# A change to a kernel

A Trainium2 kernel in raw Bass. Each change is traced through the code before it is run; then its result is given, and at the end why.

## The inputs

From the reference program:

~~~python
kernel_name = 'mk_adaln_d1_jaxref_r8_17d791'
~~~

The reference program's inputs, by name, type and shape:

~~~text
L0_attn_hidden: float32 [8, 256, 256]
L0_attn_W_pack: float32 [256, 4096]
L0_attn_W_o: float32 [2048, 256]
L0_attn_conv_k: float32 [8, 2]
L0_attn_conv_v: float32 [8, 2]
L0_ffn_w_norm: float32 [256]
L0_ffn_w_router: float32 [256, 32]
L0_ffn_w_gate: float32 [32, 256, 176]
L0_ffn_w_up: float32 [32, 256, 176]
L0_ffn_w_down: float32 [32, 176, 256]
L0_ffn_sw_gate: float32 [256, 704]
L0_ffn_sw_up: float32 [256, 704]
L0_ffn_sw_down: float32 [704, 256]
L0_ffn_w_shared_gate: float32 [256, 1]
L0_c: float32 [8, 256]
L0_wmod: float32 [256, 1536]
~~~

## The kernel

This version passes the check below. Parts that the changes do not touch are left out, as marked.

~~~python
from contextlib import ExitStack
import concourse.bass as bass
from concourse import mybir
F32 = mybir.dt.float32
F32R = mybir.dt.float32r
I32 = mybir.dt.int32
ALU = mybir.AluOpType
ACT = mybir.ActivationFunctionType
AXX = mybir.AxisListType.X
PN = 128
B, S, H = 8, 256, 256
HC = H // PN
NH, NKV, HD = 16, 8, 128
E, TOPK, F, CAP = 32, 4, 176, 128
FH = F // 2
FS = 704
FT = -(-FS // PN)
NPAIR = B // 2
LAST = NPAIR - 1
TOK = 2 * S
TT = TOK // PN
GROUPS = NKV
UNITS = 4 * GROUPS
ROPES = 3 * GROUPS
# ... lines 25 to 31 stand in the diff
SKIP = 2 * E * CAP
RING = 8
HALF = RING // 2
FREE = 1
LCOL = 64
def adaln_block(nc, x, w_pack, w_o, conv_k, conv_v, w_norm, w_router, w_gate, w_up, w_down, sw_gate, sw_up,
                sw_down, w_sgate, c_in, wmod, cos_t, sin_t, mask_t, ident_t, tri_t, ebase_t, out):
    ctx = ExitStack()
    with ctx:
        def sb(name, shape, dt=F32, where=ctx):
            return where.enter_context(nc.sbuf_tensor(name, shape, dt))
# ... lines 43 to 48 left out
        xnt_d = nc.dram_tensor("xn_transposed", [NPAIR, PN, 2, HC, TOK], F32, kind="Internal").ap()
# ... lines 50 to 60 left out
        scT = sb("scT", [PN, HC, B])
        wr = sb("wr", [PN, HC, E + 2])
        wr_hi = sb("wr_hi", [PN, HC, E + 2], F32R)
        wr_lo = sb("wr_lo", [PN, HC, E + 2], F32R)
        gidx = sb("gidx", [PN, NPAIR, TT * TOPK], I32)
        wsel = sb("wsel", [PN, NPAIR, TT * TOPK])
        sgate = sb("sgate", [PN, NPAIR, TT])
        carry = sb("carry", [PN, 2, E])
        att = ExitStack()
        hT_hi = sb("hT_hi", [PN, HC, TOK], F32R, att)
        hT_lo = sb("hT_lo", [PN, HC, TOK], F32R, att)
        qsw = sb("qsw", [PN, 2, TOK], F32, att)
        qr = sb("qr", [PN, 2, 2, TOK], F32, att)
        kr = sb("kr", [PN, TOK], F32, att)
        k0 = sb("k0", [PN, 2, S + 1], F32, att)
        v0 = sb("v0", [PN, 2, S + 1], F32, att)
        kc = sb("kc", [PN, 2, TOK], F32, att)
        vT = sb("vT", [PN, TOK], F32, att)
# ... lines 79 to 81 left out
        vN = sb("vN", [PN, 2, TOK], F32, att)
        rows8 = ExitStack()
# ... lines 84 to 87 left out
        rows8.close()
# ... lines 89 to 98 left out
        mods = ExitStack()
        wm = sb("wm", [PN, HC, 6 * H], F32, mods)
        mod = sb("mod", [B, 6 * H], F32, mods)
        mods.close()
        xnT_hi = sb("xnT_hi", [PN, HC, TOK], F32R, att)
        xnT_lo = sb("xnT_lo", [PN, HC, TOK], F32R, att)
# ... lines 105 to 120 left out
        before_eq = ExitStack()
        zz2 = sb("zz2", [PN, TT, E + TOPK], F32, before_eq)
        kept = sb("kept", [PN, TT, E], F32, before_eq)
        before_eq.close()
        eq = sb("eq", [PN, TT, TOPK, E], F32, att)
        raws = ExitStack()
        wraw = sb("wraw", [PN, HC, QKV], F32, raws)
        raws.close()
        outs = ExitStack()
        oT = sb("oT", [PN, NH, TOK], F32, outs)
        proj_w = ExitStack()
        w_hi = sb("w_hi", [PN, HC, QKV], F32R, proj_w)
        w_lo = sb("w_lo", [PN, HC, QKV], F32R, proj_w)
        proj_w.close()
        exps = ExitStack()
# ... lines 136 to 151 stand in the diff
        gat = sb("gat", [PN, TT, TOPK, H])
        gball = sb("gball", [PN, B, H])
        bas = sb("bas", [PN, 2, H])
        acc = sb("acc", [PN, 2, H])
# ... lines 156 to 168 left out
        XB = bank("XB")
# ... lines 170 to 173 left out
        st_mod, st_zero, st_base, st_xnt, st_scat = sem("st_mod"), sem("st_zero"), sem("st_base"), sem("st_xnt"), sem("st_scat")
# ... lines 175 to 182 left out
        pj_ps, pj_act, pj_dve, t2_done, rope_done, k0_done, kc_done, vt_ps, vn_done = (
            sem(n) for n in ("pj_ps", "pj_act", "pj_dve", "t2_done", "rope_done", "k0_done", "kc_done", "vt_ps", "vn_done"))
        sc_ps, sneg_done, exp_done, rinv_done, norm_done, pt_ps, pt_done, pv_ps, ot_done = (
            sem(n) for n in ("sc_ps", "sneg_done", "exp_done", "rinv_done", "norm_done", "pt_ps", "pt_done", "pv_ps", "ot_done"))
        y_ps, yg_done, x1_done, var2, std2_done, xh2_done, h2_done, rms_done, xn_done, base_done = (
            sem(n) for n in ("y_ps", "yg_done", "x1_done", "var2", "std2_done", "xh2_done", "h2_done", "rms_done", "xn_done", "base_done"))
        xnt_ps, xnt_hi_done, xnt_lo_done, lg_ps, z_done, ex_done, chosen_done, pos_ps, pos_used, route_done, wsel_done = (
            sem(n) for n in ("xnt_ps", "xnt_hi_done", "xnt_lo_done", "lg_ps", "z_done", "ex_done", "chosen_done", "pos_ps", "pos_used", "route_done", "wsel_done"))
# ... lines 191 to 195 left out
        ld_sw, ld_swd, ld_gb = sem("ld_sw"), sem("ld_swd"), sem("ld_gb")
        ld_xs = sem("ld_xs")
# ... lines 198 to 200 left out
        sw_hi_done, sw_lo_done, sh_ps, sg2_done, hs_done, dn_ps, shrow_done, acc_done, fin_done, acc_own = (
            sem(n) for n in ("sw_hi_done", "sw_lo_done", "sh_ps", "sg2_done", "hs_done", "dn_ps", "shrow_done", "acc_done", "fin_done", "acc_own"))
# ... lines 203 to 218 left out
        def x_pair(p):
            return x[bass.ds(p * TOK, TOK), :].rearrange("(t p) h -> p t h", p=PN)
# ... lines 221 to 229 left out
        def later(n):
            return not isinstance(n, int) or n > 0
        block = ctx.enter_context(nc.Block())
        @block.sync
        def _(sp):
            sp.dma_start(c_sb[:, :], c_in).then_inc(ld_c, 16)
            sp.dma_start(ident[:, :], ident_t).then_inc(ld_c, 16)
            sp.dma_start(wm[:, :, :], wmod.rearrange("(c p) n -> p c n", p=PN)).then_inc(ld_wm, 16)
            sp.dma_start(xin[:, :, :], x_pair(0)).then_inc(ld_xin, 16)
            for j in W_ORDER:
                sp.dma_start(wraw[:, :, j * WC:(j + 1) * WC],
                             w_pack.rearrange("(c p) n -> p c n", p=PN)[:, :, j * WC:(j + 1) * WC]).then_inc(ld_w[j], 16)
            sp.wait_ge(mod_done, 1)
            sp.dma_start(mod_d, mod[:, :]).then_inc(st_mod, 16)
            sp.wait_ge(fills, 1)
            sp.dma_start(slots_d.rearrange("(a p) h -> p a h", p=PN),
                         vN[:, 0, 0:H].unsqueeze(1).broadcast_to([PN, E, H])).then_inc(st_zero, 16)
            sp.wait_ge(st_mod, 16)
            def pair_loads(p):
                if later(p):
                    sp.wait_ge(base_done, 2 * p)
                for b in range(2):
                    sp.dma_start(bcm[:, b, :], mod_d[bass.ds(2 * p + b, 1), 2 * H:6 * H].rearrange("a n -> (a n)")
                                 .partition_broadcast(PN)).then_inc(ld_bcm, 16)
                sp.dma_start(xres[:, :, :], x_pair(p)).then_inc(ld_xres, 16)
            def pair_stores(p):
                sp.wait_ge(base_done, 2 * p + 2)
                sp.dma_start(base_d[bass.ds(p * TOK, TOK), :].rearrange("(t p) h -> p t h", p=PN), h2[:, :, :]).then_inc(st_base, 16)
                sp.wait_ge(xnt_hi_done, 2 * p + 2)
                sp.wait_ge(xnt_lo_done, 2 * p + 2)
                for part, src in ((0, xnT_hi), (1, xnT_lo)):
                    sp.dma_start(xnt_d[bass.ds(p, 1), :, part, :, :].rearrange("a p c s -> (a p) c s"),
                                 src[:, :, :].bitcast(F32)).then_inc(st_xnt, 16)
            def next_x(p):
                sp.wait_ge(ht_ps, p)
                sp.dma_start(xin[:, :, :], x_pair(p)).then_inc(ld_xin, 16)
            pair_loads(0)
            next_x(1)
            with sp.Fori(0, NPAIR - 2) as p:
# ... lines 269 to 271 left out
            pair_stores(NPAIR - 2)
            pair_loads(NPAIR - 1)
            def expert_weights(e, i):
                two = slice(2 * i, 2 * i + 2)
                for dst, src in ((wgu[:, two, :, 0:F], w_gate), (wgu[:, two, :, F:2 * F], w_up)):
                    sp.dma_start(dst.rearrange("p e c f -> p (e c) f"),
                                 src[bass.ds(e, 2), :, :].rearrange("a (c p) f -> p (a c) f", p=PN)).then_inc(ld_e[i], 16)
# ... lines 279 to 289 stand in the diff
            def slot_rows(e, i):
                sp.dma_start(xe[:, 2 * i:2 * i + 2, :], slots_d[bass.ds(e * CAP, 2 * CAP), :].rearrange("(a p) h -> p a h", p=PN))\
                  .then_inc(ld_xe[i], 16)
            sp.wait_ge(st_base, 16 * NPAIR + FREE)
            sp.wait_ge(st_scat, 16 * (NPAIR + 1) * TT * TOPK)
            for i in range(HALF):
                slot_rows(2 * i, i)
            sp.dma_start(gball[:, :, :], mod_d[:, 5 * H:6 * H].partition_broadcast(PN)).then_inc(ld_gb, 16)
            def residual(tile, par):
                sp.dma_start(bas[:, par, :], rows(base_d, tile * PN)).then_inc(ld_bas[par], 16)
            for j in range(2):
                residual(j, j)
            with sp.Fori(1, E // RING) as r:
                for i in range(HALF):
                    sp.wait_ge(ye_ps, RING * r + (2 * i + 2 - RING))
                    slot_rows(RING * r + 2 * i, i)
                    expert_weights(RING * r + 2 * i, i)
            for tile in range(NPAIR * TT):
                sp.wait_ge(fin_done, tile + 1)
                sp.dma_start(rows(out, tile * PN), fin[:, tile % 2, :]).then_inc(st_out[tile % 2], 16)
                if tile + 2 < NPAIR * TT:
                    residual(tile + 2, tile % 2)
            for par in range(2):
                sp.wait_ge(st_out[par], 16 * NPAIR * TT // 2 + FREE)
        @block.scalar
        def _(act):
            for dst, src in ((cosT[:, :], cos_t), (sinT[:, :], sin_t), (mask[:, :], mask_t), (tri[:, :], tri_t),
# ... lines 317 to 319 left out
                act.dma_start(dst, src).then_inc(ld_const, 16)
# ... lines 321 to 326 left out
            def prepare_norm(p):
                act.wait_ge(var1, p + 1)
                act.activation(std1[:, 0, :], mv1[:, :, 1], ACT.Sqrt, bias=LN_EPS).then_inc(std1_done, 1)
            def prepare_h(p, own):
                act.wait_ge(ht_ps, p + 1)
                act.wait_ge(modt_done, 1)
                if later(p):
                    act.wait_ge(rope_done, ROPES * p)
                for c in range(HC):
# ... lines 336 to 340 left out
                if later(p):
                    act.wait_ge(pj_ps, UNITS * p)
                act.activation(hT_hi[:, :, :], qsw[:, :, :], ACT.Copy).then_inc(h_hi_done, 1)
            def project(p, m):
# ... lines 345 to 347 left out
                if r == 2:
                    if m >= 4 or later(p):
# ... lines 350 to 354 left out
                if rope >= 2 or later(p):
# ... lines 356 to 359 left out
            def k_tap(p, g):
                if g >= 1 or later(p):
                    act.wait_ge(kc_done, GROUPS * p + g)
# ... lines 363 to 365 left out
            def exps_of(p, n):
# ... lines 367 to 369 left out
                for j, (a, z) in enumerate(((0, PN), (PN, 3 * PN))):
# ... lines 371 to 373 left out
            def v_rows(p, g):
                act.wait_ge(vt_ps, GROUPS * p + (g + 1))
                act.activation(vN[:, g % 2, :], XB[:, :], ACT.Copy).then_inc(vn_done, 1)
            def head_out(p, n):
                g, h, b = n // 4, (n % 4) // 2, n % 2
                act.wait_ge(pv_ps, UNITS * p + (n + 1))
                if n == 0 and later(p):
                    act.wait_ge(y_ps, TT * p)
# ... lines 382 to 401 left out
            prepare_norm(0)
            for n, j in enumerate(W_ORDER):
# ... lines 404 to 412 left out
            first_group(0)
            act.wait_ge(st_zero, 16)
            act.wait_ge(w_lo_done, 8)
# ... lines 416 to 422 stand in the diff
                act.activation(std2[:, 0, :], mv2[:, :, 1], ACT.Sqrt, bias=LN_EPS).then_inc(std2_done, 1)
            def post_rms(p, own):
                act.wait_ge(h2_done, 2 * p + 2)
# ... lines 426 to 430 left out
            def post_xnt(p, b):
                act.wait_ge(xnt_ps, 2 * p + (b + 1))
                if b == 0:
                    act.wait_ge(st_xnt, 32 * p + FREE)
                    act.wait_ge(lg_ps, p + FREE)
                act.activation(xnT_hi[:, :, b * S:(b + 1) * S], XB[:, :].rearrange("p (c s) -> p c s", c=HC), ACT.Copy)\
                   .then_inc(xnt_hi_done, 1)
# ... lines 438 to 441 left out
            for n in range(EARLY):
                slot(0, n)
            with act.Fori(0, LAST) as p:
                own = Chain(act, act_own, ACT_PRE + ACT_ROUND * p)
                late_units(p)
                prepare_h(p + 1, own)
# ... lines 448 to 460 stand in the diff
            late_units(LAST)
            def shared_inputs(q):
                for dst, part in ((xs_hi, 0), (xs_lo, 1)):
                    act.dma_start(dst[:, :, :].bitcast(F32), xnt_d[bass.ds(q, 1), :, part, :, :].rearrange("a p c s -> (a p) c s"))\
                       .then_inc(ld_xs, 16)
            def silu_of(q, f):
                fw = min(PN, FS - f * PN)
                act.wait_ge(sh_ps, FT * q + (f + 1))
                if f >= 2 or later(q):
                    act.wait_ge(hs_done, FT * q + (f - 1))
                act.activation(sg2[0:fw, f % 2, :], PJ[f % 2][0:fw, :], ACT.Silu).then_inc(sg2_done, 1)
            def shared_rows(q):
                for t in range(TT):
                    act.wait_ge(dn_ps, TT * q + (t + 1))
                    act.activation(shrow[:, bass.ds(TT * q + t, 1), :].rearrange("p a h -> p (a h)"), DN[t % 2][:, 0:H],
                                   ACT.Copy, scale=sgate[:, bass.ds(q, 1), t:t + 1].rearrange("p a t -> p (a t)"))\
                       .then_inc(shrow_done, 1)
            def shared(q, more=True):
                for f in range(FT):
                    silu_of(q, f)
# ... lines 481 to 492 stand in the diff
            post_xnt(LAST, 0)
            silu_of(0, 2)
            post_xnt(LAST, 1)
            silu_of(0, 3)
            post_exp(LAST)
            silu_of(0, 4)
# ... lines 499 to 505 stand in the diff
                    if n - 1 >= 2 or later(base):
                        act.wait_ge(hh_done, base + (n - 2))
                    act.activation(sgl[:, (n - 1) % 2, :], SC[(n - 1) % 2][:, 0:F], ACT.Silu).then_inc(sgl_done, 1)
                if lo <= n - 2 < hi:
                    act.wait_ge(hh_ps, base + (n - 1))
                    if n - 2 >= 2 or later(base):
# ... lines 512 to 518 left out
            for n in range(RING):
                expert_slot(0, n)
            with act.Fori(1, E // RING) as r:
                for n in range(RING):
# ... lines 523 to 529 stand in the diff
            for start in (route_done, lg_ps, st_xnt, st_base, st_out[0], st_out[1]):
                pool.sem_inc(start, FREE)
            pool.memset(vN[:, :, :], 0.0).then_inc(fills, 1)
            pool.memset(wr[:, :, :], 0.0).then_inc(fills, 1)
# ... lines 534 to 560 left out
            def of_rows(b, part):
                return bcm[:, b, part * H:(part + 1) * H].unsqueeze(1).broadcast_to([PN, 2, H])
            def post_h2(p, b, step, own):
                h = h2[:, 2 * b:2 * b + 2, :]
                if step == 0:
                    pool.wait_ge(xh2_done, p + 1)
                    own(pool.tensor_tensor(h, h, of_rows(b, 2), ALU.mult))
                else:
                    pool.tensor_tensor(h, h, of_rows(b, 1), ALU.add).then_inc(h2_done, 1)
            def post_base(p, b, step, own):
                h = h2[:, 2 * b:2 * b + 2, :]
                if step == 0:
                    pool.wait_ge(xn_done, p + 1)
                    own(pool.tensor_tensor(h, h, of_rows(b, 3), ALU.mult))
                else:
                    pool.tensor_tensor(h, h, xres[:, 2 * b:2 * b + 2, :], ALU.add).then_inc(base_done, 1)
            def late_units(p):
                for n in range(EARLY, UNITS):
                    if n + 4 < UNITS:
                        rope(p, n + 4)
                    if n == EARLY:
                        pool.wait_ge(route_done, p + FREE)
                        met(pool)
                    scatter(n - EARLY)
                for c in range(UNITS - EARLY, TT * TOPK):
                    scatter(c)
            for n in range(EARLY):
# ... lines 588 to 594 left out
            with pool.Fori(0, LAST) as p:
# ... lines 596 to 598 left out
                rope(p + 1, 1)
                pool.wait_ge(ld_xres, 16 * (p + 1))
                post_x1(p, 0)
                rope(p + 1, 3)
# ... lines 603 to 612 stand in the diff
            pool.wait_ge(ld_xres, 16 * NPAIR)
            for b in range(2):
                post_x1(LAST, b)
            for n in range(4):
                post_h2(LAST, n // 2, n % 2, own)
            for n in range(4):
                post_base(LAST, n // 2, n % 2, own)
            pool.wait_ge(route_done, NPAIR + FREE)
# ... lines 621 to 624 left out
            for q in range(NPAIR):
# ... lines 626 to 633 left out
        def _(dve):
            pre = Chain(dve, dve_own)
            dve.wait_ge(sct_ps, 1)
            dve.tensor_copy(scT[:, :, :], PT[0][:, 0:HC * B].rearrange("p (c b) -> p c b", b=B)).then_inc(sct_done, 1)
            dve.wait_ge(mod_ps, 1)
            for j, bk in enumerate((PJ[0], PJ[1], SC[0])):
                pre(dve.tensor_copy(mod[:, j * 512:(j + 1) * 512], bk[0:B, :]))
            for part in (1, 4):
                pre(dve.tensor_scalar(mod[:, part * H:(part + 1) * H], mod[:, part * H:(part + 1) * H], 1.0, None, ALU.add))
            for part in (2, 5):
                gate = mod[:, part * H:(part + 1) * H]
                pre(dve.scalar_tensor_tensor(gabs[:, :], gate, -1.0, gate, ALU.mult, ALU.max))
                pre(dve.tensor_scalar(gabs[:, :], gabs[:, :], 0.25, None, ALU.max))
                pre(dve.tensor_scalar(gsgn[:, :], gate, 0.0, 2.0, ALU.is_ge, ALU.mult))
                pre(dve.scalar_tensor_tensor(gate, gsgn[:, :], -1.0, gabs[:, :], ALU.add, ALU.mult))
# ... lines 649 to 655 stand in the diff
                own(last, plain=True)
# ... lines 657 to 662 stand in the diff
                    last = dve.tensor_scalar(xin[:, t, :], xin[:, t, :], mv1[:, t, 0:1], std1[:, 1, t:t + 1],
                                             ALU.subtract, ALU.mult)
                last.then_inc(xhat_done, 1)
            def prepare_lo(p):
                dve.wait_ge(h_hi_done, p + 1)
                dve.tensor_tensor(hT_lo[:, :, :], qsw[:, :, :], hT_hi[:, :, :].bitcast(F32), ALU.subtract).then_inc(h_lo_done, 1)
            def project(p, m):
                g, r = m // 4, m % 4
                dve.wait_ge(pj_act, UNITS * p + (m + 1))
                if r == 2:
                    if g >= 1 or later(p):
                        dve.wait_ge(vt_ps, GROUPS * p + g)
# ... lines 675 to 678 left out
            def k_conv(p, g):
                dve.wait_ge(k0_done, GROUPS * p + (g + 1))
# ... lines 681 to 688 left out
            def scores(p, n):
# ... lines 690 to 693 left out
                for j, (a, z) in enumerate(((0, PN), (PN, 3 * PN))):
# ... lines 695 to 698 left out
            def normalise(p, n):
# ... lines 700 to 702 left out
                for j, (a, z) in enumerate(((0, PN), (PN, 3 * PN))):
# ... lines 704 to 710 left out
            def slot(p, n):
# ... lines 712 to 716 left out
                if m < UNITS:
                    project(p, m)
                if m < UNITS and m % 4 == 2:
# ... lines 720 to 725 stand in the diff
                dve.tensor_tensor(w_lo[:, :, j * WC:(j + 1) * WC], wraw[:, :, j * WC:(j + 1) * WC],
                                  w_hi[:, :, j * WC:(j + 1) * WC].bitcast(F32), ALU.subtract).then_inc(w_lo_done, 1)
                if n == 0:
                    prepare_lo(0)
            dve.wait_ge(wr_hi_done, 1)
            dve.tensor_tensor(wr_lo[:, :, :], wr[:, :, :], wr_hi[:, :, :].bitcast(F32), ALU.subtract).then_inc(wr_lo_done, 1)
# ... lines 732 to 734 left out
            dve.wait_ge(st_mod, 16)
            pre(dve.memset(zz[:, :, E:E + TOPK], SENTINEL))
            assert pre.n == DVE_PRE, pre.n
# ... lines 738 to 743 stand in the diff
                if b == 0:
                    dve.wait_ge(ld_bcm, 32 * (p + 1))
                dve.wait_ge(y_ps, TT * p + (2 * b + 2))
# ... lines 747 to 756 left out
            def post_xhat(p, own):
                dve.wait_ge(std2_done, p + 1)
                own(dve.reciprocal(std2[:, 1, :], std2[:, 0, :]))
                dve.wait_ge(st_base, 16 * p + FREE)
                for t in range(TT):
                    last = dve.tensor_scalar(h2[:, t, :], xres[:, t, :], mv2[:, t, 0:1], std2[:, 1, t:t + 1],
                                             ALU.subtract, ALU.mult)
# ... lines 764 to 770 left out
                last.then_inc(xn_done, 1)
            def post_xnt(p, b):
                dve.wait_ge(xnt_hi_done, 2 * p + (b + 1))
# ... lines 774 to 785 stand in the diff
                    last = dve.max(top8[:, t, :], zz[:, t, :])
                own(last, plain=True)
                for t in range(TT):
                    last = dve.match_replace(zz2[:, t, :], top8[:, t, :], zz[:, t, :], TAKEN)
                own(last)
                dve.tensor_scalar(chosen[:, :, :], zz2[:, :, 0:E], TAKEN / 2, None, ALU.is_lt).then_inc(chosen_done, 1)
            def post_probs(p, own):
                dve.wait_ge(ex_done, p + 1)
                own(dve.tensor_reduce(red[:, 1, :], ex[:, :, :], AXX, ALU.add))
                own(dve.reciprocal(red[:, 3, :], red[:, 1, :]))
# ... lines 796 to 802 stand in the diff
                dve.tensor_tensor(key[:, :, :], pos, ebase[:, :].unsqueeze(1).broadcast_to([PN, TT, E]), ALU.add).then_inc(pos_used, 1)
# ... lines 804 to 809 stand in the diff
                own(dve.tensor_scalar(late[:, :, :], key8[:, :, 0:TOPK], 0.0, float(SKIP), ALU.is_equal, ALU.mult))
                dve.scalar_tensor_tensor(sidx[:, :].rearrange("p (t k) -> p t k", k=TOPK), key8[:, :, 0:TOPK], -1.0,
                                         late[:, :, :], ALU.add, ALU.add).then_inc(route_done, 1)
# ... lines 813 to 823 left out
            for n in range(EARLY):
                slot(0, n)
            with dve.Fori(0, LAST) as p:
                own = Chain(dve, dve_own, DVE_PRE + DVE_ROUND * p)
                late_units(p, own)
                prepare_lo(p + 1)
                post_gate(p, 0)
                first_group(p + 1)
# ... lines 832 to 862 stand in the diff
                if f == 0 and later(q):
                    dve.wait_ge(dn_ps, TT * q)
                dve.tensor_tensor(hs[0:fw, f, :], SC[f % 2][0:fw, :], sg2[0:fw, f % 2, :], ALU.mult).then_inc(hs_done, 1)
            post_xn(LAST, own)
            hidden(0, 0)
            hidden(0, 1)
            post_xnt(LAST, 0)
# ... lines 870 to 883 stand in the diff
                    if n >= 2 or later(base):
                        dve.wait_ge(gu_ps, base + (n - 1))
                    dve.tensor_copy(xeT[:, n % 2, :], PJ[n % 2][:, 0:H]).then_inc(xe_done, 1)
                if lo <= n - 1 < hi:
                    dve.wait_ge(sgl_done, base + n)
                    if n - 1 >= 2 or later(base):
# ... lines 890 to 892 left out
                if lo <= n - 3 < hi:
                    dve.wait_ge(ye_ps, base + (n - 2))
                    pair = (n - 3) // 2
                    if pair >= 2 or later(base):
# ... lines 897 to 899 left out
            def combine(q, t):
                own = Chain(dve, acc_own, TOPK * (TT * q + t))
                dve.wait_ge(shrow_done, TT * q + (t + 1))
                dve.wait_ge(ld_gat[t], 16 * TOPK * (q + 1))
                before = shrow[:, bass.ds(TT * q + t, 1), :].rearrange("p a h -> p (a h)")
                for k in range(TOPK):
                    own(dve.scalar_tensor_tensor(
                        acc[:, t % 2, :], gat[:, t, k, :],
                        wsel[:, bass.ds(q, 1), t * TOPK + k:t * TOPK + k + 1].rearrange("p a t -> p (a t)"),
                        before, ALU.mult, ALU.add))
                    before = acc[:, t % 2, :]
                dve.wait_ge(st_out[t % 2], 8 * TT * q + 16 * (t // 2) + FREE)
                dve.tensor_tensor(fin[:, t % 2, :], acc[:, t % 2, :],
                                  gball[:, bass.ds(2 * q + t // 2, 1), :].rearrange("p a h -> p (a h)"),
                                  ALU.mult).then_inc(acc_done, 1)
                dve.wait_ge(acc_done, TT * q + (t + 1))
                dve.wait_ge(ld_bas[t % 2], 8 * TT * q + 16 * (t // 2 + 1))
                dve.tensor_tensor(fin[:, t % 2, :], fin[:, t % 2, :], bas[:, t % 2, :], ALU.add).then_inc(fin_done, 1)
            for n in range(RING):
                expert_slot(0, n)
            with dve.Fori(1, E // RING) as r:
                for n in range(RING):
                    expert_slot(RING * r, n, lo=-RING)
# ... lines 923 to 937 stand in the diff
                (w1, w2), (x1, x2) = hi_lo
                steps = [(c, a, b_) for c in range(pieces) for a, b_ in ((w1, x1), (w1, x2), (w2, x1))]
                for n, (c, a, b_) in enumerate(steps):
# ... lines 941 to 943 left out
            for c in range(HC):
# ... lines 945 to 948 left out
            for j, bk in enumerate((PJ[0], PJ[1], SC[0])):
                for c in range(HC):
                    last = pe.matmul(bk[0:B, :], scT[:, c, :], wm[:, c, j * 512:(j + 1) * 512], start=(c == 0), stop=(c == HC - 1))
# ... lines 952 to 957 left out
            def prepare_t(p):
                pe.wait_ge(xhat_done, p + 1)
                for c in range(HC):
# ... lines 961 to 963 left out
            def project(p, m):
# ... lines 965 to 969 left out
                if m >= 2 or later(p):
                    pe.wait_ge(pj_act, UNITS * p + (m - 1))
                    pe.wait_ge(pj_dve, UNITS * p + (m - 1))
                halves(PJ[m % 2][:, :], HC,
                       ((lambda c: w_hi[:, c, cols], lambda c: w_lo[:, c, cols]),
                        (lambda c: hT_hi[:, c, :], lambda c: hT_lo[:, c, :]))).then_inc(pj_ps, 1)
            def scores(p, n):
                g, h, b = n // 4, (n % 4) // 2, n % 2
                if n < 2 and later(p):
# ... lines 979 to 981 left out
                if n % 4 == 0:
                    pe.wait_ge(kc_done, GROUPS * p + (g + 1))
# ... lines 984 to 987 left out
                pe.matmul(SC[n % 2][:, 0:PN], q[:, 0:PN], k[:, 0:PN], start=True, stop=True)
                pe.matmul(SC[n % 2][:, PN:3 * PN], q[:, PN:S], k, start=True, stop=True).then_inc(sc_ps, 1)
            def v_transpose(p, g):
# ... lines 991 to 999 stand in the diff
                last.then_inc(vt_ps, 1)
            def p_transpose(p, n):
                pe.wait_ge(norm_done, UNITS * p + (n + 1))
# ... lines 1003 to 1007 left out
            def weighted_v(p, n):
# ... lines 1009 to 1012 left out
                if n % 4 == 0:
                    pe.wait_ge(vn_done, GROUPS * p + (g + 1))
# ... lines 1015 to 1021 left out
                    pe.wait_ge(w_lo_done, m + 1)
                project(0, m)
            pe.wait_ge(w_lo_done, 8)
            pe.wait_ge(ld_wo, 16)
# ... lines 1026 to 1034 stand in the diff
                        v_transpose(p, n // 4)
                if T_LAG <= n < UNITS + T_LAG:
                    p_transpose(p, n - T_LAG)
                if n >= PV_LAG:
                    weighted_v(p, n - PV_LAG)
            def late_units(p):
                for n in range(EARLY, UNITS + PV_LAG):
                    unit(p, n)
                pe.wait_ge(pt_done, UNITS * (p + 1))
            def output(p, t):
# ... lines 1045 to 1049 left out
                last.then_inc(y_ps, 1)
            def post_xnt(p, b):
                if b == 0:
                    pe.wait_ge(xn_done, p + 1)
                else:
                    pe.wait_ge(xnt_lo_done, 2 * p + 1)
                for c in range(HC):
                    for t in range(2):
                        last = pe.transpose(XB[:, c * S + t * PN:c * S + (t + 1) * PN],
                                            xn[:, 2 * b + t, c * PN:(c + 1) * PN], ident[:, :])
                last.then_inc(xnt_ps, 1)
            def post_logits(p):
                pe.wait_ge(xnt_lo_done, 2 * p + 2)
                for t in range(TT):
                    tk = slice(t * PN, (t + 1) * PN)
                    last = halves(XB[:, t * LCOL:t * LCOL + E + 2], HC,
                                  ((lambda c: xnT_hi[:, c, tk], lambda c: xnT_lo[:, c, tk]),
                                   (lambda c: wr_hi[:, c, :], lambda c: wr_lo[:, c, :])))
                last.then_inc(lg_ps, 1)
            def post_prefix(p):
                pe.wait_ge(chosen_done, p + 1)
                if later(p):
                    pe.wait_ge(wsel_done, p)
                pe.wait_ge(ex_done, p + 1)
                for t in range(TT):
                    o = XB[:, 256 + t * E:256 + (t + 1) * E]
                    pe.matmul(o, ones[:, :], carry[:, 0, :], start=True, stop=False)
                    for u in range(t):
                        pe.matmul(o, ones[:, :], chosen[:, u, :], start=False, stop=False)
                    last = pe.matmul(o, tri[:, :], chosen[:, t, :], start=False, stop=True)
                last.then_inc(pos_ps, 1)
            for n in range(EARLY):
                unit(0, n)
            with pe.Fori(0, LAST) as p:
# ... lines 1084 to 1087 left out
                project(p + 1, 0)
                project(p + 1, 1)
                output(p, 2)
                project(p + 1, 2)
# ... lines 1092 to 1111 stand in the diff
            def expert_slot(base, n, rnd, lo=0, hi=10 ** 9):
                if lo <= n < hi:
                    if n % 2 == 0:
                        pe.wait_ge(ld_xe[n // 2], 16 * rnd)
                    if n >= 2 or later(base):
                        pe.wait_ge(xe_done, base + (n - 1))
                    for c in range(HC):
                        last = pe.transpose(PJ[n % 2][:, c * PN:(c + 1) * PN], xe[:, n % RING, c * PN:(c + 1) * PN], ident[:, :])
                    last.then_inc(xe_ps, 1)
                if lo <= n - 1 < hi:
# ... lines 1122 to 1125 left out
                    if e >= 2 or later(base):
                        pe.wait_ge(hh_done, base + (e - 1))
                    for c in range(HC):
                        last = pe.matmul(SC[e % 2][:, 0:2 * F], xeT[:, e % 2, c * PN:(c + 1) * PN], wgu[:, i, c, :],
                                         start=(c == 0), stop=(c == HC - 1))
                    last.then_inc(gu_ps, 1)
                if lo <= n - 2 < hi:
                    e = n - 2
                    pe.wait_ge(hh_done, base + (e + 1))
                    if e >= 2 or later(base):
# ... lines 1136 to 1139 left out
                if lo <= n - 3 < hi:
                    e, i = n - 3, (n - 3) % RING
                    pe.wait_ge(hht_done, base + (e + 1))
                    if e >= 2 or later(base):
# ... lines 1144 to 1149 left out
            def gate_up(q, f):
                if f == 0:
                    pe.wait_ge(ld_xs, 32 * (q + 1))
                fw = min(PN, FS - f * PN)
                if f >= 2 or later(q):
                    pe.wait_ge(hs_done, FT * q + (f - 1))
                for off, bk in ((0, PJ[f % 2]), (FS, SC[f % 2])):
                    cols = slice(off + f * PN, off + f * PN + fw)
                    last = halves(bk[0:fw, :], HC,
                                  ((lambda c: sw_hi[:, c, cols], lambda c: sw_lo[:, c, cols]),
                                   (lambda c: xs_hi[:, c, :], lambda c: xs_lo[:, c, :])))
                last.then_inc(sh_ps, 1)
            def down(q, t):
                if t == 0:
                    pe.wait_ge(hs_done, FT * (q + 1))
                if t >= 2 or later(q):
                    pe.wait_ge(shrow_done, TT * q + (t - 1))
                for f in range(FT):
                    fw = min(PN, FS - f * PN)
                    last = pe.matmul(DN[t % 2][:, 0:H], hs[0:fw, f, t * PN:(t + 1) * PN], swd[0:fw, f, :],
                                     start=(f == 0), stop=(f == FT - 1))
                last.then_inc(dn_ps, 1)
            pe.wait_ge(yg_done, 2 * NPAIR)
            pe.wait_ge(sw_lo_done, 1)
            gate_up(0, 0)
            gate_up(0, 1)
            post_xnt(LAST, 0)
            gate_up(0, 2)
            post_xnt(LAST, 1)
            gate_up(0, 3)
            post_logits(LAST)
            gate_up(0, 4)
            post_prefix(LAST)
            gate_up(0, 5)
# ... lines 1184 to 1195 stand in the diff
                for n in range(RING):
                    expert_slot(RING * r, n, r + 1, lo=-RING)
# ... lines 1198 to 1204 stand in the diff
                    down(q, t)
_INS = ['L0_attn_hidden', 'L0_attn_W_pack', 'L0_attn_W_o', 'L0_attn_conv_k', 'L0_attn_conv_v', 'L0_ffn_w_norm',
        'L0_ffn_w_router', 'L0_ffn_w_gate', 'L0_ffn_w_up', 'L0_ffn_w_down', 'L0_ffn_sw_gate', 'L0_ffn_sw_up',
        'L0_ffn_sw_down', 'L0_ffn_w_shared_gate', 'L0_c', 'L0_wmod']
# ... lines 1209 to 1221 left out
def kernel(**inputs):
# ... lines 1223 to 1229 left out
    for n, a in enumerate(host):
# ... lines 1231 to 1239 left out
~~~

## The check

Each version is built for the chip and then run in the instruction-level simulator with its race detector on. The run must end, and the outputs must be finite and agree with the reference within bounds. A version can fail by a data race, a semaphore race, a deadlock, NaN or inf, wrong values, a read of memory that it has not written, or a refusal by the build. The simulator fills memory that was never written with NaN and refuses most reads of bytes that still belong to an earlier tile.

## Change 1, to the kernel above

~~~diff
--- before.py
+++ after.py
@@ -25,7 +25,7 @@
 QKV = (NH + 2 * NKV) * HD
 LN_EPS, RMS_EPS = 1e-5, 1e-6
 ROPE_OF = {0: 0, 1: 1, 3: 2}
-EARLY = 20
+EARLY = 24
 T_LAG, PV_LAG = 2, 3
 PROB_FLOOR = -87.34
 SENTINEL, TAKEN = 1.0, -1000.0
@@ -136,16 +136,18 @@
         wgu = sb("wgu", [PN, RING, HC, 2 * F], F32, exps)
         wd = sb("wd", [FH, RING, 2, H], F32, exps)
         sw_hi = sb("sw_hi", [PN, HC, 2 * FS], F32R, exps)
+        sw_stack = ExitStack()
+        swraw = sb("swraw", [PN, HC, 2 * FS], F32, sw_stack)
+        sw_stack.close()
         sw_lo = sb("sw_lo", [PN, HC, 2 * FS], F32R, exps)
         exps.close()
         outs.close()
         shar = ExitStack()
-        swraw = sb("swraw", [PN, HC, 2 * FS], F32, shar)
         swd = sb("swd", [PN, FT, H], F32, shar)
-        xs_hi = sb("xs_hi", [PN, HC, TOK], F32R, shar)
-        xs_lo = sb("xs_lo", [PN, HC, TOK], F32R, shar)
         shar.close()
         att.close()
+        xs_hi = sb("xs_hi", [PN, HC, TOK], F32R)
+        xs_lo = sb("xs_lo", [PN, HC, TOK], F32R)
         hs = sb("hs", [PN, FT, TOK])
         sg2 = sb("sg2", [PN, 2, TOK])
         shrow = sb("shrow", [PN, NPAIR * TT, H])
@@ -279,11 +281,14 @@
                 sp.dma_start(wd[:, two, :, :].rearrange("p e c h -> p (e c) h"),
                              w_down[bass.ds(e, 2), :, :].rearrange("a (c p) h -> p (a c) h", p=FH)).then_inc(ld_e[i], 16)
             sp.wait_ge(pj_ps, UNITS * NPAIR)
+            for n, src in enumerate((sw_gate, sw_up)):
+                sp.dma_start(swraw[:, :, n * FS:(n + 1) * FS], src.rearrange("(c p) f -> p c f", p=PN)).then_inc(ld_sw, 16)
+            sp.wait_ge(st_xnt, 32 * LAST + FREE)
+            for dst, part in ((xs_hi, 0), (xs_lo, 1)):
+                sp.dma_start(dst[:, :, :].bitcast(F32), xnt_d[0, :, part, :, :]).then_inc(ld_xs, 16)
             for i in range(HALF):
                 expert_weights(2 * i, i)
             sp.wait_ge(y_ps, TT * NPAIR)
-            for n, src in enumerate((sw_gate, sw_up)):
-                sp.dma_start(swraw[:, :, n * FS:(n + 1) * FS], src.rearrange("(c p) f -> p c f", p=PN)).then_inc(ld_sw, 16)
             sp.dma_start(swd[:, 0:FT - 1, :], sw_down[0:(FT - 1) * PN, :].rearrange("(t p) h -> p t h", p=PN)).then_inc(ld_swd, 16)
             sp.dma_start(swd[0:FS - (FT - 1) * PN, FT - 1, :], sw_down[(FT - 1) * PN:FS, :]).then_inc(ld_swd, 16)
             pair_stores(NPAIR - 1)
@@ -416,7 +421,7 @@
             def late_units(p):
                 for n in range(EARLY, UNITS + PV_LAG):
                     slot(p, n)
-                    if n == UNITS - 2 and p is not LAST:
+                    if n == UNITS - 3 and p is not LAST:
                         prepare_norm(p + 1)
             def post_std(p):
                 act.wait_ge(var2, p + 1)
@@ -448,13 +453,13 @@
                 first_group(p + 1)
                 for n in range(EARLY):
                     slot(p + 1, n)
-                    if n == 1:
+                    if n == 2:
                         post_std(p)
-                    if n == 6:
+                    if n == 8:
                         post_rms(p, own)
-                    if n in (8, 10):
-                        post_xnt(p, (n - 8) // 2)
-                    if n == 14:
+                    if n in (13, 15):
+                        post_xnt(p, (n - 13) // 2)
+                    if n == 18:
                         post_exp(p)
                 assert own.n == ACT_ROUND, own.n
             own = Chain(act, act_own, ACT_PRE + ACT_ROUND * LAST)
@@ -481,12 +486,9 @@
                 if more:
                     shared_inputs(q + 1)
                 shared_rows(q)
-            act.wait_ge(y_ps, TT * NPAIR)
-            act.wait_ge(st_xnt, 32 * LAST + FREE)
-            shared_inputs(0)
-            post_std(LAST)
             act.wait_ge(ld_sw, 32)
             act.activation(sw_hi[:, :, :], swraw[:, :, :], ACT.Copy).then_inc(sw_hi_done, 1)
+            post_std(LAST)
             post_rms(LAST, own)
             silu_of(0, 0)
             silu_of(0, 1)
@@ -499,7 +501,6 @@
             silu_of(0, 5)
             shared_inputs(1)
             shared_rows(0)
-            shared(1)
             def expert_slot(base, n, lo=0, hi=10 ** 9):
                 if lo <= n - 1 < hi:
                     act.wait_ge(gu_ps, base + n)
@@ -523,7 +524,9 @@
                     expert_slot(RING * r, n, lo=-RING)
             for n in range(4):
                 expert_slot(E, n, lo=-RING, hi=0)
-            shared(2)
+            act.wait_ge(st_xnt, 32 * NPAIR + FREE)
+            with act.Fori(1, LAST) as q:
+                shared(q)
             shared(LAST, more=False)
         @block.gpsimd
         def _(pool):
@@ -603,10 +606,10 @@
                 post_x1(p, 1)
                 for n in range(EARLY):
                     rope(p + 1, n + 4)
-                    if 2 <= n < 6:
-                        post_h2(p, (n - 2) // 2, n % 2, own)
-                    if 8 <= n < 12:
-                        post_base(p, (n - 8) // 2, n % 2, own)
+                    if 4 <= n < 8:
+                        post_h2(p, (n - 4) // 2, n % 2, own)
+                    if 12 <= n < 16:
+                        post_base(p, (n - 12) // 2, n % 2, own)
                 assert own.n == POOL_ROUND, own.n
             own = Chain(pool, pool_own, POOL_ROUND * LAST)
             late_units(LAST)
@@ -649,7 +652,7 @@
             dve.tensor_copy(gsgn[:, 0:1], gabs[:, 0:1]).then_inc(mod_done, 1)
             dve.wait_ge(modt_ps, 1)
             dve.tensor_copy(modT[:, :, 0:B], PT[0][:, 64:64 + 4 * B].rearrange("p (k b) -> p k b", b=B)).then_inc(modt_done, 1)
-            def prepare_norm(p, own):
+            def prepare_stats(p, own):
                 dve.wait_ge(ld_xin, 16 * (p + 1))
                 for t in range(TT):
                     last = dve.bn_stats(st1[:, t, :], xin[:, t, :])
@@ -657,6 +660,7 @@
                 for t in range(TT):
                     last = dve.bn_aggr(mv1[:, t, :], st1[:, t, :])
                 last.then_inc(var1, 1)
+            def prepare_norm(p, own):
                 dve.wait_ge(std1_done, p + 1)
                 own(dve.reciprocal(std1[:, 1, :], std1[:, 0, :]))
                 for t in range(TT):
@@ -720,6 +724,7 @@
                     k_conv(p, m // 4)
                 if T_LAG <= n < UNITS + T_LAG:
                     transposed(p, n - T_LAG)
+            prepare_stats(0, pre)
             prepare_norm(0, pre)
             for n, j in enumerate(W_ORDER):
                 dve.wait_ge(w_hi_done, n + 1)
@@ -738,6 +743,8 @@
             def late_units(p, own):
                 for n in range(EARLY, UNITS + T_LAG):
                     slot(p, n)
+                    if n == UNITS - 4 and p is not LAST:
+                        prepare_stats(p + 1, own)
                     if n == UNITS - 2 and p is not LAST:
                         prepare_norm(p + 1, own)
             def post_gate(p, b):
@@ -774,12 +781,13 @@
                 cols = slice(b * S, (b + 1) * S)
                 dve.tensor_tensor(xnT_lo[:, :, cols], XB[:, :].rearrange("p (c s) -> p c s", c=HC),
                                   xnT_hi[:, :, cols].bitcast(F32), ALU.subtract).then_inc(xnt_lo_done, 1)
-            def post_choice(p, own):
+            def post_logits(p, own):
                 logits = XB[:, 0:TT * LCOL].rearrange("p (t c) -> p t c", c=LCOL)[:, :, 0:E]
                 dve.wait_ge(lg_ps, p + 1 + FREE)
                 own(dve.tensor_reduce(red[:, 0, :], logits, AXX, ALU.max))
                 own(dve.tensor_tensor(zz[:, :, 0:E], logits, red[:, 0, :].unsqueeze(2).broadcast_to([PN, TT, E]), ALU.subtract))
                 dve.tensor_scalar(zz[:, :, 0:E], zz[:, :, 0:E], PROB_FLOOR, None, ALU.max).then_inc(z_done, 1)
+            def post_choice(p, own):
                 dve.wait_ge(z_done, p + 1)
                 met(dve)
                 for t in range(TT):
@@ -796,7 +804,7 @@
                 own(dve.tensor_tensor(ex[:, :, :], ex[:, :, :], red[:, 3, :].unsqueeze(2).broadcast_to([PN, TT, E]), ALU.mult))
                 own(dve.tensor_scalar(red[:, 2, :], red[:, 2, :], 1.0, None, ALU.add))
                 dve.reciprocal(sgate[:, bass.ds(p, 1), :].rearrange("p a t -> p (a t)"), red[:, 2, :])
-            def post_keys(p, own):
+            def post_slots(p, own):
                 dve.wait_ge(pos_ps, p + 1)
                 pos = XB[:, 256:256 + TT * E].rearrange("p (t e) -> p t e", e=E)
                 own(dve.scalar_tensor_tensor(kept[:, :, :], pos, float(CAP), chosen[:, :, :], ALU.is_lt, ALU.mult))
@@ -804,6 +812,7 @@
                 dve.wait_ge(pos_used, p + 1)
                 own(dve.tensor_tensor(key[:, :, :], key[:, :, :], kept[:, :, :], ALU.mult))
                 own(dve.tensor_tensor(ex[:, :, :], ex[:, :, :], kept[:, :, :], ALU.mult), plain=True)
+            def post_keys(p, own):
                 for t in range(TT):
                     last = dve.max(key8[:, t, :], key[:, t, :])
                 own(last)
@@ -832,31 +841,36 @@
                 post_gate(p, 1)
                 for n in range(EARLY):
                     slot(p + 1, n)
-                    if n == 0:
+                    if n == 1:
                         post_stats(p, own)
-                    if n == 2:
+                    if n == 3:
                         post_xhat(p, own)
-                    if n == 7:
+                    if n == 10:
                         post_xn(p, own)
-                    if n in (9, 11):
-                        post_xnt(p, (n - 9) // 2)
-                    if n == 13:
+                    if n in (13, 15):
+                        post_xnt(p, (n - 13) // 2)
+                    if n == 17:
+                        post_logits(p, own)
+                    if n == 18:
                         post_choice(p, own)
-                    if n == 15:
+                    if n == 19:
                         post_probs(p, own)
-                    if n == 17:
+                    if n == 21:
+                        post_slots(p, own)
+                    if n == 22:
                         post_keys(p, own)
-                    if n == 18:
+                    if n == 23:
                         post_weights(p, own)
                 assert own.n == DVE_ROUND, own.n
             own = Chain(dve, dve_own, DVE_PRE + DVE_ROUND * LAST)
             late_units(LAST, own)
+            dve.wait_ge(sw_hi_done, 1)
+            dve.tensor_tensor(sw_lo[:, :, :], swraw[:, :, :], sw_hi[:, :, :].bitcast(F32), ALU.subtract)\
+               .then_inc(sw_lo_done, 1)
             for b in range(2):
                 post_gate(LAST, b)
             post_stats(LAST, own)
             post_xhat(LAST, own)
-            dve.wait_ge(sw_hi_done, 1)
-            dve.tensor_tensor(sw_lo[:, :, :], swraw[:, :, :], sw_hi[:, :, :].bitcast(F32), ALU.subtract).then_inc(sw_lo_done, 1)
             def hidden(q, f):
                 fw = min(PN, FS - f * PN)
                 dve.wait_ge(sg2_done, FT * q + (f + 1))
@@ -870,14 +884,14 @@
             hidden(0, 2)
             post_xnt(LAST, 1)
             hidden(0, 3)
+            post_logits(LAST, own)
             post_choice(LAST, own)
             hidden(0, 4)
             post_probs(LAST, own)
+            post_slots(LAST, own)
             post_keys(LAST, own)
             hidden(0, 5)
             post_weights(LAST, own)
-            for f in range(FT):
-                hidden(1, f)
             def expert_slot(base, n, lo=0, hi=10 ** 9):
                 if lo <= n < hi:
                     dve.wait_ge(xe_ps, base + (n + 1))
@@ -923,15 +937,15 @@
             for n in range(3):
                 expert_slot(E, n, lo=-RING, hi=0)
             dve.wait_ge(ld_gb, 16)
-            with dve.Fori(0, 2) as q:
+            with dve.Fori(1, NPAIR) as q:
                 for f in range(FT):
-                    hidden(q + 2, f)
-                    if f >= FT - 3:
-                        combine(q, f - (FT - 3))
-                combine(q, TT - 1)
-            with dve.Fori(2, NPAIR) as q:
-                for t in range(TT):
-                    combine(q, t)
+                    hidden(q, f)
+                    if f == FT - 3:
+                        combine(q - 1, 0)
+                for t in range(1, TT):
+                    combine(q - 1, t)
+            for t in range(TT):
+                combine(LAST, t)
         @block.tensor
         def _(pe):
             def halves(out_ap, pieces, hi_lo):
@@ -991,9 +1005,9 @@
                 pe.wait_ge(pj_dve, UNITS * p + (4 * g + 3))
                 if g >= 1:
                     pe.wait_ge(vn_done, GROUPS * p + g)
-                if g == 3 and later(p):
+                if g == 4 and later(p):
                     pe.wait_ge(xnt_lo_done, 2 * p)
-                if g == 4 and later(p):
+                if g == 5 and later(p):
                     pe.wait_ge(ex_done, p)
                 for j in range(TT):
                     last = pe.transpose(XB[:, j * PN:(j + 1) * PN], vT[:, j * PN:(j + 1) * PN], ident[:, :])
@@ -1026,9 +1040,15 @@
             pe.wait_ge(wr_lo_done, 1)
             pe.wait_ge(fills, 7)
             pe.wait_ge(ld_const, 160)
-            def unit(p, n):
+            def unit(p, n, post=False):
                 if n + 4 < UNITS:
                     project(p, n + 4)
+                if post and n in (13, 15):
+                    post_xnt(p - 1, (n - 13) // 2)
+                if post and n == 17:
+                    post_logits(p - 1)
+                if post and n == 21:
+                    post_prefix(p - 1)
                 if n < UNITS:
                     scores(p, n)
                     if n % 4 == 0:
@@ -1092,20 +1112,8 @@
                 project(p + 1, 3)
                 output(p, 3)
                 for n in range(EARLY):
-                    unit(p + 1, n)
-                    if n == 8:
-                        pe.wait_ge(vn_done, GROUPS * (p + 1) + 3)
-                        post_xnt(p, 0)
-                    if n == 10:
-                        post_xnt(p, 1)
-                    if n == 12:
-                        pe.wait_ge(vn_done, GROUPS * (p + 1) + 4)
-                        post_logits(p)
-                    if n == 16:
-                        pe.wait_ge(vn_done, GROUPS * (p + 1) + 5)
-                        post_prefix(p)
-                    if n == EARLY - 1:
-                        pe.wait_ge(pos_used, p + 1)
+                    unit(p + 1, n, post=True)
+                pe.wait_ge(pos_used, p + 1)
             late_units(LAST)
             for t in range(TT):
                 output(LAST, t)
@@ -1184,12 +1192,8 @@
             pe.wait_ge(ld_swd, 32)
             for t in range(TT):
                 down(0, t)
-            for f in range(FT):
-                gate_up(1, f)
-            for t in range(TT):
-                down(1, t)
             pe.wait_ge(pos_used, NPAIR)
-            pe.wait_ge(shrow_done, 2 * TT)
+            pe.wait_ge(shrow_done, TT)
             for n in range(RING):
                 expert_slot(0, n, 1)
             with pe.Fori(1, E // RING) as r:
@@ -1198,7 +1202,7 @@
             for n in range(3):
                 expert_slot(E, n, E // RING + 1, lo=-RING, hi=0)
             pe.wait_ge(ye_done, E)
-            with pe.Fori(2, NPAIR) as q:
+            with pe.Fori(1, NPAIR) as q:
                 for f in range(FT):
                     gate_up(q, f)
                 for t in range(TT):
~~~

### Trace

1. The hunks in order.
- EARLY goes from 20 to 24.
- swraw moves to a closed stack under sw_lo; swd moves to the oT base; xs_hi and xs_lo move after `att.close()`, so hs, sg2, shrow and gat sit 8192 bytes higher.
- SP loads swraw and the first xs pair before the expert weights (ld_sw, ld_xs).
- ACT: prepare_norm at UNITS-3, post steps at n = 2, 8, 13, 15, 18; waits on y_ps and st_xnt dropped; shared(1) moves into a Fori behind a st_xnt wait.
- Pool: post_h2 at 4..7, post_base at 12..15.
- DVE: prepare_stats, post_logits and post_slots split off, posts at new n, sw_lo earlier, new final loops.
- PE: v_transpose waits move to g = 4 and 5; `unit(..., post=True)` issues post_xnt at 13 and 15, post_logits at 17, post_prefix at 21; three explicit `vn_done` waits vanish; shared(1) work moves after the experts.

2. Is swraw under sw_lo safe? The exps region is wgu 22528, wd 16384, sw_hi 11264, sw_lo 11264 = 61440 bytes, inside w_hi + w_lo = 65536. swraw and sw_lo have the same start and length. SP writes swraw after `sp.wait_ge(pj_ps, UNITS * NPAIR)` (128), when every projection is done with w. ACT reads it after ld_sw 32, and DVE subtracts after sw_hi_done, element onto the same element. The fp32 tensor_tensor has only the 1× mode by the Trainium skill's VectorE page, so no split halves reorder it. Ordered.

3. Do xs_hi and xs_lo overwrite live bytes? Each is 4096 bytes, laid over hT_hi and hT_lo. Their last reader is project(LAST, 31), covered by pj_ps 128. The DRAM source xnt_d[0] is covered by `sp.wait_ge(st_xnt, 32 * LAST + FREE)` = 97, met only when all six stores of pairs 0 to 2 are complete plus Pool's one. Pair 3's stores come later on the same SP program. PE waits ld_xs 32; shared_inputs(1) is issued after silu_of(0,5), that is sh_ps 6, so its overwrite follows gate_up(0,5). That holds.

4. Does the 8192-byte shift matter? hs falls on qsw and qr, sg2 on kr and part of k0, and shrow starts at att offset 24576, in k0's last 8 bytes, before v0. Attention is over then: `pe.wait_ge(yg_done, 2 * NPAIR)` precedes gate_up. Offsets of xnT, oT and xe depend on left-out lines, so gat or xe against xnT or swd cannot be settled.

5. Could the round deadlock? DVE post_xhat at 3 feeds Pool 4..7, h2_done feeds ACT at 8, rms_done feeds DVE at 10, xn_done feeds PE before scores 13. ACT and DVE take post_xnt after slot 13, giving xnt_lo_done for PE at 15 and again for v_transpose(4) in unit 16. Logits at PE 17, z_done at DVE 17, ex_done at ACT 18, then v_transpose(5) in unit 20. chosen_done at DVE 18 leads to prefix at PE 21, then DVE slots at 21. No cycle appears.

6. Who owns bank XB on PE in a round? v_transpose(p, g) fills XB[:, 0:512] in unit 4g; ACT empties it with `act.activation(vN[:, g % 2, :], XB[:, :], ACT.Copy).then_inc(vn_done, 1)`. Before, PE ran `pe.wait_ge(vn_done, GROUPS * (p + 1) + 3)` ahead of post_xnt, since groups 0, 1, 2 had been transposed by unit 8. Now post_xnt(p, 0) runs inside unit 13, after v_transpose for groups 0 to 3. It needs vn_done ≥ GROUPS*(p+1) + 4.

7. What does PE wait for between v_transpose(3) in unit 12 and that write? Take p = 0, pair 1.
- p_transpose(10): norm_done 32+11, which rests on exps of unit 10.
- weighted_v(9): pt_done for unit 9; its vn wait fires only at n % 4 == 0, last at weighted_v(8) in unit 11, value 8+3. That is group 2.
- project(1, 17): pj_act and pj_dve at 32+16, meaning m = 15, which ACT handles around slot 11.
- post_xnt: `pe.wait_ge(xn_done, p + 1)`, from DVE after slot 10.
None of these needs ACT to have copied group 3. ACT cannot begin that copy until vt_ps 8+4, raised by the very transpose in unit 12. The next wait for 8+4 is weighted_v(12) in unit 15, or v_transpose(4) in unit 16, both after the write.

8. Can a left-out line close it? PE's post_xnt and the start of unit are printed whole. The hidden ACT slot order could order it only if v_rows(3) stood before ACT work of about slot 11 that PE awaits. The hidden waits in p_transpose and weighted_v concern PT and ot_done of older units. The shape of the lags makes rescue unlikely.

9. Are the later uses better? post_logits at 17 follows v_transpose(4) of unit 16 and waits only xnt_lo_done; it needs vn 8+5, first awaited in weighted_v(16), unit 19. post_prefix at 21 follows v_transpose(5) of unit 20 and waits chosen_done, wsel_done, ex_done, none of them vn 8+6. The same gap occurs three times, once per removed wait. Each puts a PE write against an ACT read of one bank and quadrant, which the Trainium skill's PSUM page calls a collision that the hardware does not arbitrate.

10. Does the tail hold? After late_units(LAST), the last v rows are consumed by weighted_v(28) before outputs, so XB is free there. In the final loops combine(q-1, t) asks shrow_done 4(q-1)+t+1, already on the way; ACT waits st_xnt 129 before shared(1) fetches pair 2. No fault seen.

11. Weighing: the memory reuse of weights and xs is ordered. The removed vn_done waits leave PE's transposes into XB unordered with ACT's copy of V group 3 in the first loop round, met before anything else. The forecast is a race on the XB bank; corrupted V values would only follow from it.

Verdict before the run: it fails with a data race (chance of passing: 10 in 100).

### Result

The version failed with a data race.

~~~text
PsumBankConflict: PSUM bank conflict (core 0): Activation READ(XB) and the earlier PE WRITE(XB) both use PSUM bank 7, partitions 0-31, and nothing orders them: the earlier instruction is PE instruction #747 and engine Activation is only synchronized with PE instructions through #732.
Prior Instruction I-5733 :  PE Matmult out=[dt.float32@XB_set+384:[[512, 128], [1, 128]]] in=[dt.float32@ident_set:[[128, 128], [1, 128]], dt.float32@xn_set+384:[[1024, 128], [1, 128]]] start_tensor_calc=True stop_tensor_calc=True is_transpose=True tile_size=(128, 128) tile_position=(0, 0)  update:S[xnt_ps]++1
Current Instruction I-1062 : ACT Activation wait:S[vt_ps]>=R[Activation_tmp_1059] out=[dt.float32@vN_set+512:[[1024, 128], [1, 512]]] in=[dt.float32@XB_set:[[512, 128], [1, 512]], 0, 1, 0] func=ActivationFunctionType.Copy  update:S[vn_done]++1
~~~

## Trying a fix

Steps 6 and 7 found this fault: ACT I-1062 is `v_rows`, writing `vN_set+512`, the odd half for group 3, while PE I-5733, raising `xnt_ps`, is the last transpose of `post_xnt(0, 0)` into XB, bank 7. The repair must restore all three dropped `vn_done` waits, as step 9 requires.

~~~diff
--- before.py
+++ after.py
@@ -1044,4 +1044,6 @@
                 if n + 4 < UNITS:
                     project(p, n + 4)
+                if post and n in (13, 17, 21):
+                    pe.wait_ge(vn_done, GROUPS * p + (n // 4 + 1))
                 if post and n in (13, 15):
                     post_xnt(p - 1, (n - 13) // 2)
~~~

The waits ask for counts 4, 5 and 6 within the pair, so ACT has emptied XB of groups 3, 4 and 5 before PE writes it. The old `post_xnt` wait after unit 8 implies that `v_rows(g)` comes no later than ACT slot 4g, so a deadlock is unlikely. The main risk is a hidden second fault in the shifted buffers, such as `gball` against pair 3's `xnT` stores. Chance of passing: 80 in 100.

The patched version passed the check.

The pass confirms that the three waits end the reported conflict without a deadlock in the simulator; the patched version was not run on a chip. It cures the fault: PE holds its write until ACT's own copy has raised `vn_done`. It gives up no part of the change, only PE's freedom to start these writes early. No run tested the waits at 17 and 21 alone. That they are needed is read from the printed waits, and some waits of the units between are left out.

## Why change 1 failed

The Trainium skill's PSUM page decides the case: a TensorE write and a ScalarE read of one bank and quadrant must be ordered, because the hardware does not arbitrate. Before the change, explicit `vn_done` waits on PE ahead of each of the three post steps protected these lines. On a chip, the unordered pair could raise PSUM_COLLISION or overwrite V before its copy; the failing version was not run on one.

The trace in hindsight. The forecast of a data race was right. Steps 6 and 7 decided it and hold: pair 1 had reached group 2's count of 11, and the next wait, for 12, came only in unit 15. Step 8 called a rescue by unprinted lines unlikely, and the message settles that none orders the pair. Step 4 left the placement of `gat` and `xe` open; the patched version shares it, so the check found no fault there. The message names one of the three sites of step 9; the patch adds a wait at each.

To carry over. When work that writes a shared PSUM bank moves past another producer of that bank, or its explicit waits vanish, recount for each new place which copy-out must be complete, and find the wait, direct or through another engine's work, that orders that copy-out before the write.
